# A change to a kernel

A Trainium2 kernel in raw Bass. Each change is traced through the code before it is run; then its result is given, and at the end why.

## The inputs

From the reference program:

~~~python
kernel_name = 'mk_flamingo_gated_d2_seqx_r2_d05e49'
~~~

The reference program's inputs, by name, type and shape:

~~~text
x: float32 [2, 2048, 512]
ctx_1024: float32 [2, 77, 512]
mask_BxS2_bf0: bool [2, 77]
g_xattn: float32 [2]
g_ffn: float32 [2]
L0_xattn_W: float32 [512, 512]
L0_xattn_b: float32 [512]
L0_ffn_w_up: float32 [2048, 512]
L0_ffn_w_down: float32 [512, 2048]
L1_xattn_Wq: float32 [512, 512]
L1_xattn_bq: float32 [512]
L1_xattn_Wkv: float32 [512, 1024]
L1_xattn_bkv: float32 [1024]
L1_xattn_Wout: float32 [512, 512]
L1_xattn_bout: float32 [512]
L1_ffn_gate_w: float32 [2048, 512]
L1_ffn_up_w: float32 [2048, 512]
L1_ffn_down_w: float32 [512, 2048]
L1_ffn_s_in: float32 [1]
L1_ffn_s_in_down: float32 [1]
~~~

## The kernel

This version passes the check below. Parts that the changes do not touch are left out, as marked.

~~~python
import numpy as np
import concourse.bass as bass
from concourse import mybir
from contextlib import ExitStack
F32, F16, BF16, F8 = mybir.dt.float32, mybir.dt.float16, mybir.dt.bfloat16, mybir.dt.float8e4
U8, U16, U32 = mybir.dt.uint8, mybir.dt.uint16, mybir.dt.uint32
ALU = mybir.AluOpType
ACT = mybir.ActivationFunctionType
AX = mybir.AxisListType
P = 128
B, S, D = 2, 2048, 512
M = 77
F = 2048
KD = D // P
KF = F // P
TILES = 4
T = TILES * P
GROUPS = B * S // T
HEADS, HD = 16, 32
HC = P // HD
NC = HEADS // HC
BLOCK = 16
PIECES = F * D // (P * F)
LN_EPS, RMS_EPS = 1e-5, 1e-8
FP4_MAX, FP8_MAX = 6.0, 448.0
SHRINK = 2.0 ** -14
ROUND8 = 1.5 * 2.0 ** 20
FP4_PIECES = [(n, i) for n in range(3) for i in range(PIECES)]
QUANT_PARTS = 5
# ... lines 30 to 32 left out
LATE_QUANT, LATE_DOWN, LATE_OUT = 2, (4, 5, 6, 7), 8
# ... lines 34 to 36 left out
UPS_A = 8
UP_AT = {T2_AT + 1 + i: i for i in range(UPS_A)}
VAR4_AT = TILES * NC + 1
X4_STEPS = {VAR4_AT + 2: (0, 1), VAR4_AT + 3: (2,), VAR4_AT + 4: (3,), VAR4_AT + 5: (4,)}
STEPS = max(TILES * NC + 10, T2_AT + 1 + UPS_A)
CHUNKS = F // D
UP_SLOTS = TILES * CHUNKS
TILE_AT = (1, 6, 11, 16)
TANH_UNITS = 4
GU_AT = {TILE_AT[t] + n: 4 * t + n for t in range(TILES) for n in range(4)}
QUANT_SLOTS = [TILE_AT[t] + 4 for t in range(TILES - 1)]
UPS_AT = {0: (8,), 1: (9,), 2: (10,), 3: (11,), 5: (12, 13, 14, 15)}
FILL_AT = {
# ... lines 50 to 55 left out
SLOT_MS, SLOT_RS = {5: 0, 10: 1}, {6: 0, 10: 1}
# ... lines 57 to 59 left out
SLOT_Q = TILE_AT[-1] + 4
SLOT_LOAD, SLOT_STORE0, STORE1_AT = 17, SLOT_Q, LATE_OUT + 1
SLOT_STATS1, SLOT_NORM1 = SLOT_Q, SLOT_Q + 2
X4_AT = {0: (0, 1), 1: (2,), 2: (3,), 3: (4,)}
LAST_QUANT_AT = {SLOT_Q: 0, SLOT_Q + 1: 1, SLOT_Q + 3: 2, SLOT_Q + 4: 3}
DOWN4_FIRST, DOWN4_LAST = {QUANT_SLOTS[1]: 0}, {QUANT_SLOTS[2]: 1, SLOT_Q: 2}
OUT4_AT = {TILE_AT[3] + 2: 1, SLOT_Q + NC: 2}
SLOTS = SLOT_Q + NC + 1
TAIL_PARTS = ((0, 1), (2,), (3,), (4,))
PREP_SLOTS = SLOT_STATS1
PREPS = [(m, q) for m in range(len(FP4_PIECES)) for q in range(2, QUANT_PARTS)]
PREP_AT = {s: PREPS[len(PREPS) * s // PREP_SLOTS:len(PREPS) * (s + 1) // PREP_SLOTS] for s in range(PREP_SLOTS)}
POOL_MS = {UPS_A + 5: 0, UP_SLOTS: 1}
ROOT4_AFTER = UPS_A - 2
HT_AFTER = {3: 0, 4: 1, 6: 2, 8: 3}
WT_AT = [16 * (TILES * min(m, 2 * PIECES) + max(m - 2 * PIECES, 0)) for m in range(len(FP4_PIECES) + 1)]
WT_DONE = WT_AT[-1]
RADD = bass.bass_isa.ReduceOp.add
RMAX = bass.bass_isa.ReduceOp.max
def build(nc, x, ctx_t, ctx_n, mask, gates, s_in_r, w0, w0_t, b0_c, w_up_t, w_dn_t, wq, bq_c, wkv, bk_c,
          bv_r, wout, bout_r, gate_w, up_w, down_w, out):
    with ExitStack() as ctx:
        def sb(name, shape, dt):
            return ctx.enter_context(nc.sbuf_tensor(name, shape, dt))
        w_up = sb("w_up", [P, KD, F], F8)
        w_dn = sb("w_dn", [P, KF, D], F8)
        w_gate = sb("w_gate", [P, KD, F], BF16)
        w_gup = sb("w_gup", [P, KD, F], BF16)
        w_down = sb("w_down", [P, KF, D], BF16)
        w_q = [sb(f"w_q{i}", [P, KD, D], F16) for i in range(2)]
        w_o = [sb(f"w_o{i}", [P, KD, D], F16) for i in range(2)]
# ... lines 91 to 102 left out
        def cols(name, n):
            return sb(name, [P, n], F32)
# ... lines 105 to 119 left out
        def f16_at(at, *dims):
            return region[:, at:at + dims[0] * dims[1]].rearrange("p (a b) -> p a b", a=dims[0])
# ... lines 122 to 125 left out
        def f32_at(at, n):
            return region[:, at:at + 2 * n].bitcast(F32)
# ... lines 128 to 155 left out
        pair = sb("pair", [P, 2, F], F16)
        code_all, hq = pair[:, 0, :], pair[:, 1, :].bitcast(BF16)
        spare = pair[:, :, :].rearrange("p r f -> p (r f)").bitcast(F32)
        xqt = sb("xqt", [P, TILES, KD, P], BF16)
        hqt = sb("hqt", [P, KF, P], BF16)
        th = sb("th", [P, 2, D], F32)
        NB = F // BLOCK
        amax, sc, ex, sr = (cols(n, NB) for n in ("amax", "sc", "ex", "sr"))
        sc_b = sb("sc_b", [P, 2 * NB], BF16)
        flat_down, flat_hqt = (a[:, :, :].rearrange("p a d -> p (a d)") for a in (w_down, hqt))
        last_t = xqt[:, :, :, :].rearrange("p t k c -> p (t k) c")
        xqt_rows = xqt[:, :, :, :].rearrange("p t k c -> p t (k c)")
        NW = PIECES * NB
        kept_w = [a[:, at:at + 2 * NW].bitcast(F32) for a, at in ((flat_down, 0), (flat_down, 2 * NW), (flat_hqt, 0))]
        scale_w = [a[:, at:at + 2 * NW] for a, at in ((flat_down, 4 * NW), (flat_down, 6 * NW), (flat_hqt, 2 * NW))]
        kept = [kept_w[n][:, i * NB:(i + 1) * NB] for n, i in FP4_PIECES]
        scale_b = [scale_w[n][:, 2 * i * NB:2 * (i + 1) * NB] for n, i in FP4_PIECES]
        piece_in = (hid[:, :], x3[:, :, :].rearrange("p t d -> p (t d)"))
        ct = xb[:, 0:2, :].rearrange("p a d -> p (a d)")[:, 0:KD * B * M].rearrange("p (k n) -> p k n", k=KD)
        et = g32[:, :, :].rearrange("p a d -> p (a d)")[:, 0:KD * B * M].rearrange("p (k n) -> p k n", k=KD)
        mask_b = xqt_rows[0:1, 2, :].bitcast(U8)[:, 0:B * M].rearrange("p (b m) -> p b m", b=B)
        w0_s = stage_w[:, 0:2048].rearrange("p (k d) -> p k d", k=KD)
        w0t_s = stage_w[:, 2048:4096].rearrange("p (k d) -> p k d", k=KD)
        wkv_s = stage_w[:, 4096:8192].rearrange("p (k d) -> p k d", k=KD)
        spare_w = spare.rearrange("p (k d) -> p k d", k=KD)
        hid_w = hid[:, :].rearrange("p (k d) -> p k d", k=KD)
        bank = [ctx.enter_context(nc.psum_tensor(f"bank{i}", [P, D], F32)) for i in range(8)]
        names = ("pool_step pool_const dve_step loaded_small loaded_w0 loaded_w0t loaded_b0 loaded_kv loaded_q "
                 "loaded_o loaded_up loaded_dn loaded_piece0 loaded_piece1 split wout_hi wout_lo ctx_psum ctx_done tern_part tern_done wsum_all "
                 "wmax_part wmax_all piece_read piece_codes wt_done last_turn0 last_turn1 tanh_done").split()
        per = dict(xin=32, var1=2, var2=1, var3=1, var4=2, rstd1=2, rstd2=1, rstd3=1, rstd4=2,
                   xn1=4, xn2=4, xn3=4, tr1=4, tr2=4, tr3=4, xh1=4, xh2=4, xh3=4, xl1=4, xl2=4, xl3=4,
                   sc1=4, nm1=4, ex1=4, p1t=4, p1h=4, p1l=4, o1=4, x1=4,
                   up=16, g32=16, hh=16, hl=16, sq=16, ms=2, rms=2, ht_even=64, ht_odd=64, dn=4, x2=4,
                   qp=4, q32=4, qh=4, ql=4, sc3=16, nm3=16, p3=16, p3t=16, p3h=16,
                   p3l=16, o3=16, on3=4, ott=4, oth=4, otl=4, out3=4, x3=4,
                   xq=2, xqt=32, gu=16, th=16, gate=16, hg=TANH_UNITS, hid=16, hq=4, hqt=64, dn4=4,
                   out4=4, stored=32)
        ahead = dict(stored=per["stored"])
        sm = {n: ctx.enter_context(nc.semaphore("p_" + n)) for n in names}
        sg = {n: ctx.enter_context(nc.semaphore("g_" + n)) for n in per}
        def tile_at(n, lag):
            t, c = divmod(n - lag, NC)
            return t if c == NC - 1 and 0 <= t < TILES else None
        def tile1_at(n, lag):
            return START1.index(n - lag) if n - lag in START1 else None
        def state_bank(stage, t):
            return bank[t % 2 + (4 if stage == 2 and t >= 2 else 0)]
        def want_ht(eng, g, t):
            want(eng, ("ht_even", "ht_odd")[t % 2], g, 32 * (t // 2 + 1))
        def want(eng, name, g, k=None):
            eng.wait_ge(sg[name], g * per[name] + (per[name] if k is None else k) + ahead.get(name, 0))
        x_g_ap = x.rearrange("b (g t p) d -> g b p t d", t=TILES // B, p=P)
        out_g_ap = out.rearrange("b (g t p) d -> g b p t d", t=TILES // B, p=P)
        block = ctx.enter_context(nc.Block())
        @block.sync
        def _(sp):
            def load(dst, src, name):
                sp.dma_start(dst, src).then_inc(sm[name], 16)
            def load_x(g):
                for b in range(B):
                    sp.dma_start(xin[:, 2 * b:2 * b + 2, :], x_g_ap[g, b]).then_inc(sg["xin"], 16)
            def chunks(w, k):
                return w.rearrange("(k p) d -> p k d", k=k)
            def load_piece(dst, n, i, m):
                name = f"loaded_piece{m % 2}"
                w = (gate_w, up_w, down_w)[n]
                if n < 2:
                    load(dst.rearrange("p (c d) -> p c d", c=TILES),
                         w.rearrange("(c p) d -> p c d", p=P)[:, TILES * i:TILES * (i + 1), :], name)
                else:
                    load(dst, w[i * P:(i + 1) * P, :], name)
# ... lines 228 to 241 left out
            for i in range(2):
                load(stage_dn[i].rearrange("p (k d) -> p k d", k=KF // 2),
                     chunks(w_dn_t, KF)[:, i * KF // 2:(i + 1) * KF // 2, :], "loaded_dn")
            sp.wait_ge(sm["ctx_psum"], 3)
            load(stage_w.rearrange("p (k f) -> p k f", k=KD), chunks(w_up_t, KD), "loaded_up")
            load_x(0)
            sp.wait_ge(sm["split"], 1)
            for m, (n, i) in enumerate(FP4_PIECES):
                if m < 2:
                    sp.wait_ge(sm["ctx_done"], 2)
                else:
                    sp.wait_ge(sm["wmax_part"], m - 1)
                load_piece(piece_in[m % 2], n, i, m)
            def turn(m):
                n, i = FP4_PIECES[m]
                sp.wait_ge(sm["piece_codes"], m + 1)
                if n == 2:
                    sp.dma_start_transpose(w_down[:, :, i * P:(i + 1) * P], hq[:, :]).then_inc(sm["wt_done"], 16)
                else:
                    for t in range(TILES):
                        c = TILES * i + t
                        sp.dma_start_transpose((w_gate, w_gup)[n][:, :, c * P:(c + 1) * P],
                                               hq[:, t * D:(t + 1) * D]).then_inc(sm["wt_done"], 16)
            def turn_ht(g, t):
                done = ("ht_even", "ht_odd")[t % 2]
                for i, made in enumerate(("hh", "hl")):
                    want(sp, made, g, CHUNKS * (t + 1))
                    if t >= 2 and i == 0:
                        want(sp, "dn", g, t - 1)
                    sp.dma_start_transpose(ht[i][:, t % 2], hn[i][:, t % 2]).then_inc(sg[done], 16)
            for m, (n, i) in enumerate(FP4_PIECES):
                if m < 2:
                    sp.wait_ge(sm["wmax_part"], len(FP4_PIECES) - 1 + m)
                else:
                    sp.wait_ge(sm["piece_read"], m - 1)
                load_piece(piece_in[m % 2], n, i, m)
                if m >= 2:
                    turn(m - 2)
                if m in HT_AFTER:
                    turn_ht(0, HT_AFTER[m])
            for m in (-2, -1):
                turn(len(FP4_PIECES) + m)
            def turn_x(g, h):
                want(sp, "xq", g, h + 1)
                if h:
                    want(sp, "xqt", g, 16)
                sp.dma_start_transpose(xqt[:, 2 * h:2 * h + 2].rearrange("p t k c -> p (t k) c"),
                                       hq[:, 2 * h * D:2 * (h + 1) * D]).then_inc(sg["xqt"], 16)
            def turn_h(g, t):
                want(sp, "hq", g, t + 1)
                if t:
                    want(sp, "dn4", g, t)
                sp.dma_start_transpose(hqt[:, :, :], hq[:, :]).then_inc(sg["hqt"], 16)
            def turn_last(g, a):
                want(sp, "hq", g, TILES + a)
                want(sp, "gu", g)
                sp.dma_start_transpose(last_t[:, a * KF // 2:(a + 1) * KF // 2, :],
                                       hq[:, 2 * a * D:2 * (a + 1) * D]).then_inc(sm[f"last_turn{a}"], 16)
            def turns(g, g1):
                turn_x(g, 0)
# ... lines 302 to 320 left out
        def _(pool):
# ... lines 322 to 330 left out
            pool.wait_ge(sm["tern_part"], 2)
            eng.tensor_tensor(wsum[:, 1:2], wsum[:, 1:2], wsum[:, 2:3], ALU.add).then_inc(sm["pool_step"], 1)
            pool.wait_ge(sm["pool_step"], 4)
            for i in (1, 0):
# ... lines 335 to 337 left out
            def root(stage, g):
                want(pool, f"var{stage}", g)
                eng.tensor_tensor(rstd[:, 0, :], ve[:, 0, :], powers[:, 0, :], ALU.pow).then_inc(sg[f"rstd{stage}"], 1)
            def root1(g, a):
                want(pool, "var1", g, a + 1)
                ts = slice(2 * a, 2 * a + 2)
                eng.tensor_tensor(rstd[:, 0, ts], ve[:, 0, ts], powers[:, 0, ts], ALU.pow).then_inc(sg["rstd1"], 1)
            def root4(g, a):
                want(pool, "var4", g, a + 1)
                eng.tensor_tensor(rstd[:, 1, 2 * a:2 * a + 2], ve[:, 1, 2 * a:2 * a + 2], powers[:, 0, 0:2],
                                  ALU.pow).then_inc(sg["rstd4"], 1)
            def phase_a(g3, g1):
                if g1 is not None:
                    root1(g1, 1)
                    want(pool, "var2", g1)
                    eng.tensor_tensor(sdev[:, :, :], ve2[:, :, :], powers[:, :, :], ALU.pow).then_inc(sg["rstd2"], 1)
                if g3 is not None:
                    root4(g3, 0)
            def phase_b(g, s4):
                for s in range(UP_SLOTS):
                    t, n = divmod(s, CHUNKS)
                    ns = slice(n * D, (n + 1) * D)
                    want(pool, "hh", g, s + 1)
                    if t >= 2 and n == 0:
                        want_ht(pool, g, t - 2)
                    eng.tensor_tensor(hn[1][:, t % 2, ns], g32[:, s % 2, :], hn[0][:, t % 2, ns],
                                      ALU.subtract).then_inc(sg["hl"], 1)
                    if s4 is not None and s == ROOT4_AFTER:
                        root4(s4, 1)
                    if s + 1 in POOL_MS:
                        a = POOL_MS[s + 1]
                        want(pool, "ms", g, a + 1)
                        ts = slice(2 * a, 2 * a + 2)
                        eng.tensor_tensor(rms[:, ts], ms[:, ts], powers[:, 1, ts], ALU.pow).then_inc(sg["rms"], 1)
                root(3, g)
                if g + 1 < GROUPS:
                    root1(g + 1, 0)
                for c in range(NC):
                    want(pool, "qh", g, c + 1)
                    eng.tensor_tensor(qt[1][:, c, :], q32[:, c % 2, :], qt[0][:, c, :],
                                      ALU.subtract).then_inc(sg["ql"], 1)
            root1(0, 0)
            phase_a(None, 0)
            pool.wait_ge(sm["wmax_all"], 3)
            eng.partition_all_reduce(red[:, 2:5], wmax[:, :], P, RMAX).then_inc(sm["wsum_all"], 1)
            phase_b(0, None)
# ... lines 384 to 390 left out
        def _(act):
            eng = nc.scalar
            act.wait_ge(sm["loaded_small"], 4 * 16)
            eng.activation(tg[:, :], gate_in[:, :], ACT.Tanh).then_inc(sm["tanh_done"], 1)
            act.wait_ge(sm["loaded_o"], 16)
            eng.activation(w_o[0][:, :, :], spare_w, ACT.Copy).then_inc(sm["wout_hi"], 1)
            dump = w_down[:, :, :].rearrange("p k d -> p (k d)")
            act.wait_ge(sm["loaded_dn"], 2 * 16)
            for i in range(2):
                eng.activation(dump[:, i * F * KD // 2:(i + 1) * F * KD // 2], stage_dn[i], ACT.Abs,
                               accum_out=wsum[:, 1 + i:2 + i]).then_inc(sm["tern_part"], 1)
            act.wait_ge(sm["loaded_up"], 16)
            act.wait_ge(sm["tern_part"], 2)
            eng.activation(dump, stage_w, ACT.Abs, accum_out=wsum[:, 0:1]).then_inc(sm["tern_part"], 1)
            def x_hi(stage, g, t):
                want(act, f"tr{stage}", g, t + 1)
                eng.activation(xt[0][:, :, t * P:(t + 1) * P],
                               state_bank(stage, t)[:, :].rearrange("p (k t) -> p k t", k=KD),
                               ACT.Copy).then_inc(sg[f"xh{stage}"], 1)
            def stage1(g, n):
                if (u := tile1_at(n, 1)) is not None:
# ... lines 412 to 416 left out
                if (u := tile1_at(n, 4)) is not None:
                    want(act, "p1t", g, u + 1)
                    eng.activation(pt1[0][:, u % 2, :], bank[u % 2][0:M, P:2 * P], ACT.Copy).then_inc(sg["p1h"], 1)
                if n == T2_AT + 1:
                    for t in range(TILES):
                        x_hi(2, g, t)
            def up(g, s):
                t, n = divmod(s, CHUNKS)
                want(act, "up", g, s + 1)
                if s >= 2:
                    want(act, "hl", g, s - 1)
                eng.activation(g32[:, s % 2, :], bank[s % 2][:, :], ACT.Gelu).then_inc(sg["g32"], 1)
                if t >= 2 and n == 0:
                    want_ht(act, g, t - 2)
                eng.activation(hn[0][:, t % 2, n * D:(n + 1) * D], bank[s % 2][:, :], ACT.Gelu).then_inc(sg["hh"], 1)
                want(act, "g32", g, s + 1)
                eng.activation(sq[:, :], g32[:, s % 2, :], ACT.Square,
                               accum_out=ssq[:, t, n:n + 1]).then_inc(sg["sq"], 1)
            def tanh4(g, u):
                want(act, "gate", g, u + 1)
                if u >= 2:
                    want(act, "hid", g, u - 1)
                eng.activation(th[:, u % 2, :], bank[4][:, :], ACT.Tanh, scale=half_cg[:, :]).then_inc(sg["th"], 1)
            def silu4(g, u):
                want(act, "gate", g, u + 1)
                if u >= 2:
                    want(act, "hid", g, u - 1)
                eng.activation(th[:, u % 2, :], bank[4][:, :], ACT.Silu, scale=cg[:, :]).then_inc(sg["th"], 1)
            def query(g, c):
                want(act, "qp", g, c + 1)
                if c >= 2:
                    want(act, "ql", g, c - 1)
                eng.activation(q32[:, c % 2, :], bank[2 + c % 2][:, :], ACT.Identity,
                               bias=bq[:, c:c + 1]).then_inc(sg["q32"], 1)
                eng.activation(qt[0][:, c, :], bank[2 + c % 2][:, :], ACT.Identity,
                               bias=bq[:, c:c + 1]).then_inc(sg["qh"], 1)
            def powers_of(g, n):
                want(act, "nm3", g, n + 1)
                if n >= 2:
                    want(act, "p3t", g, n - 1)
                t, c = divmod(n, NC)
                for j in range(HC):
                    h = HC * c + j
                    last = eng.activation(p3[:, n % 2, j, :], bank[4 + n % 2][:, j * M:(j + 1) * M], ACT.Exp,
                                          bias=nm3[:, n % 2, j:j + 1], accum_out=rs3[:, t % 2, h:h + 1])
                last.then_inc(sg["p3"], 1)
            def attend(g, n):
                if 2 <= n <= TILES * NC + 1:
# ... lines 465 to 468 left out
                    eng.activation(pt3[0][0:M, m % 2], bank[6 + m % 2][0:M, :].rearrange("p (h t) -> p h t", h=HC),
                                   ACT.Copy).then_inc(sg["p3h"], 1)
                if 0 < n < TILES * NC:
                    powers_of(g, n)
                t = tile_at(n, 6)
                if t is not None:
# ... lines 475 to 477 left out
                    eng.activation(ot[0], bank[3][:, :].rearrange("p (k t) -> p k t", k=KD),
                                   ACT.Copy).then_inc(sg["oth"], 1)
            def load_x(g):
                want(act, "x2", g - 1)
                for b in range(B):
                    eng.dma_start(xin[:, 2 * b:2 * b + 2, :], x_g_ap[g, b]).then_inc(sg["xin"], 16)
            def store(g, b):
                want(act, "out4", g, 2 * b + 2)
                eng.dma_start(out_g_ap[g, b], x3[:, 2 * b:2 * b + 2, :]).then_inc(sg["stored"], 16)
            def phase_a(g3, g1):
                for n in range(STEPS):
                    if g1 is not None:
                        stage1(g1, n)
                    if g3 is not None:
                        attend(g3, n)
                    if g3 and n == STORE1_AT:
                        store(g3 - 1, 1)
                    if g1 is not None and n in UP_AT:
                        up(g1, UP_AT[n])
            def phase_b(g, s4):
                for s in range(SLOTS):
                    if s4 is not None and s in GU_AT:
                        (tanh4 if GU_AT[s] < TANH_UNITS else silu4)(s4, GU_AT[s])
                    for u in UPS_AT.get(s, ()):
                        up(g, u)
                    if s == SLOT_LOAD and g + 1 < GROUPS:
                        load_x(g + 1)
                    for t in T3_AT.get(s, ()):
                        x_hi(3, g, t)
                    if s == SLOT_STORE0 and s4 is not None:
                        store(s4, 0)
                    if s == SLOT_Q + NC - 1:
                        powers_of(g, 0)
                    if SLOT_Q <= s < SLOT_Q + NC:
                        query(g, s - SLOT_Q)
# ... lines 513 to 524 left out
        def _(dve):
            eng = nc.vector
            steps = [0]
            def done(ins):
                steps[0] += 1
                ins.then_inc(sm["dve_step"], 1)
            def settle():
                dve.wait_ge(sm["dve_step"], steps[0])
            def split(hi, lo, src):
                done(eng.tensor_copy(hi, src))
                settle()
                done(eng.tensor_tensor(lo, src, hi, ALU.subtract))
# ... lines 537 to 562 left out
            settle()
            eng.tensor_tensor(w_q[1][:, :, :], hid_w, w_q[0][:, :, :], ALU.subtract).then_inc(sm["split"], 1)
            dve.wait_ge(sm["loaded_kv"], 5 * 16)
            dve.wait_ge(sm["tanh_done"], 1)
            for b in range(B):
                done(eng.tensor_scalar(sq[0:M, :], x3[0:M, b, :], tg[0:M, 0:1], None, ALU.mult))
# ... lines 569 to 599 left out
            for n, i, w, name, stages in ((1, 1, w_dn, "loaded_dn", stage_dn), (2, 0, w_up, "loaded_up", [stage_w])):
                dve.wait_ge(sm[name], 16 * len(stages))
                dve.wait_ge(sm["wsum_all"], n)
                done(eng.tensor_scalar(thr[:, i:i + 1], red[:, i:i + 1], 0.5 / (F * D), None, ALU.mult))
# ... lines 604 to 614 left out
            def tile_stats(stage, g, src, t):
                done(eng.bn_stats(stats[:, 1 if stage == 4 else 0, t, :], src[:, t, :]))
            def norm_stats(stage, g, tiles=range(TILES)):
                s = 1 if stage == 4 else 0
                ts = slice(tiles[0], tiles[-1] + 1)
                settle()
                for t in tiles:
                    done(eng.bn_aggr(mv[:, s, t, :], stats[:, s, t, :]))
                settle()
                dst = ve2[:, 0, ts] if stage == 2 else ve[:, s, ts]
                if stage == 2:
                    done(eng.tensor_copy(ve2[:, 1, :], mv[:, 0, :, 1]))
                    settle()
                eng.tensor_scalar(dst, mv[:, s, ts, 1], LN_EPS, None, ALU.add).then_inc(sg[f"var{stage}"], 1)
            def norm(stage, g, src, tiles=range(TILES)):
                want(dve, f"rstd{stage}", g, 1 + tiles[0] // 2 if stage == 1 else None)
# ... lines 631 to 645 left out
            def x_lo(stage, g, t):
                want(dve, f"xh{stage}", g, t + 1)
                sl = slice(t * P, (t + 1) * P)
                eng.tensor_tensor(xt[1][:, :, sl], state_bank(stage, t)[:, :].rearrange("p (k t) -> p k t", k=KD),
                                  xt[0][:, :, sl], ALU.subtract).then_inc(sg[f"xl{stage}"], 1)
            def stats1(g):
                want(dve, "xin", g)
                for t in (0, 1):
                    tile_stats(1, g, xin, t)
                norm_stats(1, g, (0, 1))
            def stage1(g, n):
# ... lines 657 to 674 left out
                if (u := tile1_at(n, 5)) is not None:
                    settle()
                    want(dve, "o1", g, u + 1)
                    eng.scalar_tensor_tensor(xin[:, u, :], bank[u % 2][:, :], rr1[:, u:u + 1],
                                             xin[:, u, :], ALU.mult, ALU.add).then_inc(sg["x1"], 1)
                if (u := tile1_at(n, 6)) is not None:
                    want(dve, "x1", g, u + 1)
# ... lines 682 to 689 left out
            def mean_square(g, a):
                ts = slice(2 * a, 2 * a + 2)
                want(dve, "sq", g, UP_SLOTS // 2 * (a + 1))
                done(eng.tensor_reduce(ms[:, ts], ssq[:, ts, :], AX.X, ALU.add))
                settle()
                eng.tensor_scalar(ms[:, ts], ms[:, ts], 1.0 / F, None, ALU.mult).then_inc(sg["ms"], 1)
            def root_scale(g, a):
                ts = slice(2 * a, 2 * a + 2)
                want(dve, "rms", g, a + 1)
                done(eng.tensor_scalar(rr2[:, ts], rms[:, ts], RMS_EPS, None, ALU.add))
                settle()
                done(eng.reciprocal(rr2[:, ts], rr2[:, ts]))
                settle()
                done(eng.tensor_scalar(rr2[:, ts], rr2[:, ts], tg[:, 2:3], None, ALU.mult))
                settle()
            def down2(g, t):
                want(dve, "dn", g, t + 1)
                eng.scalar_tensor_tensor(xb[:, t, :], bank[2 + t % 2][:, :], rr2[:, t:t + 1], xin[:, t, :],
                                         ALU.mult, ALU.add).then_inc(sg["x2"], 1)
            def down2_stats(g, t):
                down2(g, t)
                want(dve, "x2", g, t + 1)
                tile_stats(3, g, xb, t)
            def block_scales(peaks, sc, ex, sr, sc_b, scale, gain):
                settle()
                done(eng.tensor_scalar(sc, peaks, scale, FP8_MAX, ALU.mult, ALU.min))
# ... lines 716 to 731 left out
                done(eng.tensor_scalar(sr, sr, gain, None, ALU.mult))
            def quantise(src, scale, gain, parts, last, piece=None, tiles=range(TILES)):
                nt = len(tiles)
                bs, fs = (slice(tiles[0] * n, (tiles[0] + nt) * n) for n in (NB // 4, D))
                peaks, sc_, ex_, sr_ = (a[:, bs] for a in (amax, sc, ex, sr))
                sc_b_ = sc_b[:, 2 * bs.start:2 * bs.stop]
                if piece is not None:
                    sr_, sc_b_ = kept[piece], scale_b[piece]
                code, hq_ = code_all[:, fs], hq[:, fs]
                tops = src.bitcast(BF16).rearrange("p (n two) -> p n two", two=2)[:, :, 1]
                blocks = src.rearrange("p (b j) -> p b j", j=BLOCK)
                nb = NB // 4 * nt
                if 0 in parts:
                    done(eng.tensor_reduce(peaks, blocks, AX.X, ALU.max, apply_absolute_value=True))
                if 1 in parts:
                    block_scales(peaks, sc_, ex_, sr_, sc_b_, scale, gain)
                if 2 in parts:
                    settle()
                    done(eng.tensor_tensor(blocks, blocks, sr_.unsqueeze(2).to_broadcast([P, nb, BLOCK]), ALU.mult))
                if 3 in parts:
                    settle()
                    top = FP4_MAX * SHRINK
                    ins = eng.tensor_scalar(code, tops, top, -top, ALU.min, ALU.max)
                    if piece is not None:
                        ins.then_inc(sm["piece_read"], 1)
                        dve.wait_ge(sm["piece_read"], piece + 1)
                    else:
                        done(ins)
                        settle()
                    done(eng.tensor_scalar(code.bitcast(U16), code.bitcast(U16), 0.5, 2.0 ** -9, ALU.add, ALU.mult))
                    settle()
                    done(eng.tensor_scalar(code.bitcast(U16), code.bitcast(U16), 2.0 ** 9, None, ALU.mult))
                if 4 in parts:
                    settle()
                    pairs, hq_pairs = (a.rearrange("p (b i two) -> p b i two", i=BLOCK // 2, two=2) for a in (code, hq_))
                    wide = sc_b_.rearrange("p (b two) -> p b two", two=2).unsqueeze(2).to_broadcast([P, nb, BLOCK // 2, 2])
                    eng.tensor_tensor(hq_pairs, pairs, wide, ALU.mult).then_inc(last, 1)
            def x4(g, a):
                want(dve, "rstd4", g, a + 1)
                for t in (2 * a, 2 * a + 1):
                    done(eng.tensor_scalar(xb[:, t, :], x3[:, t, :], mv[:, 1, t, 0:1], rstd[:, 1, t:t + 1],
                                           ALU.subtract, ALU.mult))
                settle()
            def quant_x4(g, a, parts):
                src = xb[:, 2 * a:2 * a + 2, :].rearrange("p t d -> p (t d)")
                quantise(src, x_sc[:, :], x_g[:, :], parts, sg["xq"], tiles=(2 * a, 2 * a + 1))
            def hidden(g, u, buf=hid):
                n = u % 4
                want(dve, "th", g, u + 1)
                eng.scalar_tensor_tensor(th[:, u % 2, :], th[:, u % 2, :], 1.0, bank[4][:, :], ALU.add,
                                         ALU.mult).then_inc(sg["hg"], 1)
                want(dve, "hg", g, u + 1)
                want(dve, "gu", g, u + 1)
                eng.tensor_tensor(buf[:, n * D:(n + 1) * D], th[:, u % 2, :], bank[5][:, :], ALU.mult).then_inc(sg["hid"], 1)
            def hidden_whole(g, u, buf=hid):
                n = u % 4
                want(dve, "th", g, u + 1)
                want(dve, "gu", g, u + 1)
                eng.tensor_tensor(buf[:, n * D:(n + 1) * D], th[:, u % 2, :], bank[5][:, :], ALU.mult).then_inc(sg["hid"], 1)
            def quant4(g, t, parts, buf=hid):
                want(dve, "hid", g, 4 * t + 4)
                if QUANT_PARTS - 1 in parts:
                    if t:
                        want(dve, "hqt", g, 16 * t)
                    else:
                        want(dve, "xqt", g)
                scale, gain = (h_sc, h_g) if 4 * t < TANH_UNITS else (hs_sc, hs_g)
                quantise(buf[:, :], scale[:, :], gain[:, :], parts, sg["hq"])
            def out4(g, t, b=7):
                want(dve, "dn4", g, t + 1)
                eng.scalar_tensor_tensor(x3[:, t, :], bank[b][:, :], kd[:, :], x3[:, t, :], ALU.mult,
                                         ALU.add).then_inc(sg["out4"], 1)
            def prepare(m, q):
                n, i = FP4_PIECES[m]
                if q == PREPS[0][1]:
                    if i == 0:
                        block_scales(kept_w[n], th[:, 0, :], th[:, 1, :], kept_w[n], scale_w[n],
                                     wsc[:, n:n + 1], wg[:, n:n + 1])
                    j = len(FP4_PIECES) + m
                    dve.wait_ge(sm[f"loaded_piece{m % 2}"], 16 * (j // 2 + 1))
                if q == QUANT_PARTS - 1 and m:
                    dve.wait_ge(sm["wt_done"], WT_AT[m])
                quantise(piece_in[m % 2], None, None, [q], sm["piece_codes"], m)
            def row_max(g, n):
                want(dve, "sc3", g, n + 1)
                eng.tensor_reduce(nm3[:, n % 2, :], bank[4 + n % 2][:, 0:HC * M].rearrange("p (h m) -> p h m", h=HC),
                                  AX.X, ALU.max, negate=True).then_inc(sg["nm3"], 1)
            def attend(g, n):
                t = tile_at(n, 5)
                if t is not None:
                    want(dve, "o3", g, NC * t + NC)
# ... lines 823 to 846 left out
                if t is not None:
# ... lines 848 to 850 left out
                    eng.scalar_tensor_tensor(x3[:, t, :], bank[3][:, :], tg[:, 1:2], xb[:, t, :],
                                             ALU.mult, ALU.add).then_inc(sg["x3"], 1)
                    want(dve, "x3", g, t + 1)
                    tile_stats(4, g, x3, t)
# ... lines 855 to 860 left out
            def phase_a(g3, g1):
                for n in range(STEPS):
                    if g1 is not None and n == T2_AT + 1:
                        x_lo(2, g1, 0)
                    if g3 is not None:
                        attend(g3, n)
                    if g3 and n == LATE_QUANT:
                        quant4(g3 - 1, TILES - 1, (4,))
                    if g3 and n == LATE_OUT:
                        out4(g3 - 1, TILES - 1, 3)
                    if g1 is not None:
                        stage1(g1, n)
            def phase_b(g, s4):
                if s4 is not None:
                    norm_stats(4, s4, (2, 3))
                for s in range(SLOTS):
                    if s in SLOT_DOWN2[:-1] and s4 is None:
                        down2_stats(g, SLOT_DOWN2.index(s))
                    if s == SLOT_DOWN2[-1]:
                        down2_stats(g, TILES - 1)
                        norm_stats(3, g)
                    if s == SLOT_NORM3:
                        norm(3, g, xb)
                    if s4 is not None and s in X4_AT:
                        if 0 in X4_AT[s]:
                            x4(s4, 1)
                        elif s in GU_AT:
                            hidden(s4, GU_AT[s])
                        quant_x4(s4, 1, X4_AT[s])
                    for t in T3_AT.get(s - 1, ()):
                        x_lo(3, g, t)
                    if s4 is not None and s in GU_AT and s not in X4_AT:
                        (hidden if GU_AT[s] < TANH_UNITS else hidden_whole)(s4, GU_AT[s])
                    if s == SLOT_STATS1 and g + 1 < GROUPS:
                        stats1(g + 1)
                    if s == SLOT_NORM1 and g + 1 < GROUPS:
                        norm(1, g + 1, xin, (0, 1))
                    if s == SLOT_Q + NC - 1:
                        row_max(g, 0)
                        row_max(g, 1)
                    if s4 is None:
                        if s in SLOT_MS:
                            mean_square(g, SLOT_MS[s])
                        for m, q in PREP_AT.get(s, []):
                            prepare(m, q)
                    if s4 is not None:
                        if s in QUANT_SLOTS:
                            t = QUANT_SLOTS.index(s)
                            quant4(s4, t, (0, 1))
                            if s in SLOT_MS:
                                mean_square(g, SLOT_MS[s])
                            quant4(s4, t, (2,))
                        if s in SLOT_DOWN2[:-1]:
                            down2_stats(g, SLOT_DOWN2.index(s))
                        if s in LAST_QUANT_AT:
                            quant4(s4, TILES - 1, (LAST_QUANT_AT[s],))
                        if s in QUANT_SLOTS:
                            if t == 1:
                                out4(s4, 0)
                            quant4(s4, t, (3, 4))
                        if s in OUT4_AT:
                            out4(s4, OUT4_AT[s])
                    if s in SLOT_RS:
                        root_scale(g, SLOT_RS[s])
            def block_maxima(m):
                n, i = FP4_PIECES[m]
                dve.wait_ge(sm[f"loaded_piece{m % 2}"], 16 * (m // 2 + 1))
                eng.tensor_reduce(kept[m], piece_in[m % 2].rearrange("p (b j) -> p b j", j=BLOCK),
                                  AX.X, ALU.max, apply_absolute_value=True).then_inc(sm["wmax_part"], 1)
            stats1(0)
            norm(1, 0, xin, (0, 1))
            for n in range(STEPS):
# ... lines 933 to 935 left out
                if n % 2 == 0 and n // 2 < len(FP4_PIECES):
                    block_maxima(n // 2)
            dve.wait_ge(sm["wmax_part"], len(FP4_PIECES))
            for n in range(3):
                eng.tensor_reduce(wmax[:, n:n + 1], kept_w[n], AX.X, ALU.max).then_inc(sm["wmax_all"], 1)
            dve.wait_ge(sm["wsum_all"], 3)
            def scalar(out, a, b, op, c=None, op1=None):
                done(eng.tensor_scalar(out, a, b, c, op, op1) if op1 is not None else eng.tensor_scalar(out, a, b, None, op))
                settle()
# ... lines 945 to 958 left out
            scalar(hs_sc[:, :], kap_s[:, :], 1 / FP4_MAX, ALU.mult)
            scalar(hs_g[:, :], kap_s[:, :], SHRINK, ALU.mult)
            scalar(kap[:, :], half_cg[:, :], inv[:, 1:2], ALU.mult)
            scalar(kap[:, :], kap[:, :], s_in[:, 1:2], ALU.mult)
            scalar(h_sc[:, :], kap[:, :], 1 / FP4_MAX, ALU.mult)
            scalar(h_g[:, :], kap[:, :], SHRINK, ALU.mult)
            scalar(kd[:, :], inv[:, 2:3], tg[:, 3:4], ALU.mult)
            phase_b(0, None)
            dve.wait_ge(sm["piece_read"], len(FP4_PIECES))
            dve.wait_ge(sm["wt_done"], WT_DONE)
            for g in range(GROUPS - 1):
                phase_a(g, g + 1)
                phase_b(g + 1, g)
            g = GROUPS - 1
            phase_a(g, None)
            norm_stats(4, g, (2, 3))
            x4(g, 1)
            bufs = (hid, xin[:, :, :].rearrange("p t d -> p (t d)"))
            def quant_tail(t, parts):
                want(dve, "hid", g, 4 * t + 4)
                if QUANT_PARTS - 1 in parts:
                    if t:
                        want(dve, "hqt", g, 16 * t)
                    else:
                        want(dve, "xqt", g)
                quantise(bufs[t % 2], hs_sc[:, :], hs_g[:, :], parts, sg["hq"])
            def quant_last(a, parts):
                want(dve, "hid", g, 4 * TILES - 2 + 2 * a)
                if QUANT_PARTS - 1 in parts:
                    want(dve, "hqt", g, 16 * (TILES - 1))
                quantise(bufs[1][:, 2 * a * D:2 * (a + 1) * D], hs_sc[:, :], hs_g[:, :], parts, sg["hq"],
                         tiles=(2 * a, 2 * a + 1))
# ... lines 991 to 1005 left out
        def _(pe):
            mm, tr = nc.tensor.matmul, nc.tensor.transpose
            def product(out, pairs):
                for n, (lhs, rhs) in enumerate(pairs):
                    last = mm(out, lhs, rhs, start=(n == 0), stop=(n == len(pairs) - 1))
                return last
# ... lines 1012 to 1073 left out
            def up(g, s, halves=(0, 1)):
                t, n = divmod(s, CHUNKS)
                if 0 not in halves:
                    pass
                elif s < 2:
                    want(pe, "xl2", g, s + 1)
                else:
                    want(pe, "hh", g, s - 1)
                    if n == 0 and t >= 2:
                        want(pe, "xl2", g, t + 1)
                ts = slice(t * P, (t + 1) * P)
                for h in halves:
                    for k in range(h * KD // 2, (h + 1) * KD // 2):
                        for i in range(2):
                            last = mm(bank[s % 2][:, :], xt[i][:, k, ts], w_up[:, k, n * D:(n + 1) * D],
                                      start=(k == 0 and i == 0), stop=(k == KD - 1 and i == 1))
                if 1 in halves:
                    last.then_inc(sg["up"], 1)
# ... lines 1092 to 1121 left out
            def down4(g, t):
                want(pe, *(("out4", g, t) if t else ("p3l", g)))
                want(pe, "hqt", g, 16 * (t + 1))
                product(bank[7][:, :], [(hqt[:, k, :], w_down[:, k, :]) for k in range(KF)]).then_inc(sg["dn4"], 1)
            def late_down(g, q):
                if q == 0:
                    want(pe, "qh", g + 1)
                    want(pe, "hqt", g)
                for k in range(4 * q, 4 * q + 4):
                    last = mm(bank[3][:, :], hqt[:, k, :], w_down[:, k, :], start=(k == 0), stop=(k == KF - 1))
                if q == 3:
                    last.then_inc(sg["dn4"], 1)
            def query(g, c):
                if c >= 2:
                    want(pe, "qh", g, c - 1)
                else:
                    want(pe, "x2", g, c + 3)
                cs = slice(c * P, (c + 1) * P)
                product(bank[2 + c % 2][:, :],
                        [pr for k in range(KD) for pr in ((w_q[0][:, k, cs], xt[0][:, k, :]),
                                                          (w_q[0][:, k, cs], xt[1][:, k, :]),
                                                          (w_q[1][:, k, cs], xt[0][:, k, :]))]).then_inc(sg["qp"], 1)
# ... lines 1144 to 1202 left out
            def phase_a(g3, g1):
                for n in range(STEPS):
                    if g3 is not None:
                        attend(g3, n)
                    if g1 is not None:
                        stage1(g1, n)
                    if g3 and n in LATE_DOWN:
                        late_down(g3 - 1, LATE_DOWN.index(n))
            def phase_b(g, s4):
                for s in range(SLOTS):
                    if s4 is not None and s in GU_AT:
                        gate_up(s4, GU_AT[s])
                    if s4 is not None and s in DOWN4_FIRST:
                        down4(s4, DOWN4_FIRST[s])
                    for kind, k, halves in FILL_AT.get(s, ()):
                        if kind == "up":
                            up(g, k, halves)
                        else:
                            down(g, *divmod(k, 4), s4 is None, halves)
                    for t in T3_AT.get(s, ()):
                        x_t(3, g, t)
                    if s == SLOT_Q + NC - 1:
                        scores(g, 0)
                        scores(g, 1)
                    if SLOT_Q <= s < SLOT_Q + NC:
                        if s == SLOT_Q:
                            want(pe, "xl3", g)
                        query(g, s - SLOT_Q)
                    if s4 is not None and s in DOWN4_LAST:
                        down4(s4, DOWN4_LAST[s])
            phase_a(None, 0)
            phase_b(0, None)
            pe.wait_ge(sm["piece_codes"], len(FP4_PIECES))
            pe.wait_ge(sm["wt_done"], WT_DONE)
            for g in range(GROUPS - 1):
                phase_a(g, g + 1)
                phase_b(g + 1, g)
            g = GROUPS - 1
            phase_a(g, None)
            for u in range(4 * TILES):
                gate_up(g, u)
                if u >= 2 * 4 and u % 4 == 1:
                    down4(g, u // 4 - 2)
# ... lines 1246 to 1252 left out
def kernel(x, ctx_1024, mask_BxS2_bf0, g_xattn, g_ffn, L0_xattn_W, L0_xattn_b, L0_ffn_w_up, L0_ffn_w_down,
# ... lines 1254 to 1257 left out
    def rows(a, n):
        return np.broadcast_to(a, (n,) + a.shape)
    def by_chunk(a):
        return a.reshape(KD, P).T
# ... lines 1262 to 1275 left out
    ins, args = {}, {}
    for name, a in arrays.items():
        a = np.ascontiguousarray(a)
        ins[f"in_{name}"] = a
        args[name] = nc.dram_tensor(f"in_{name}", a.shape, mybir.dt.from_np(a.dtype), kind="ExternalInput").ap()
    out = nc.dram_tensor("out_x", (B, S, D), F32, kind="ExternalOutput").ap()
# ... lines 1282 to 1284 left out
~~~

## The check

Each version is built for the chip and then run in the instruction-level simulator with its race detector on. The run must end, and the outputs must be finite and agree with the reference within bounds. A version can fail by a data race, a semaphore race, a deadlock, NaN or inf, wrong values, a read of memory that it has not written, or a refusal by the build. The simulator fills memory that was never written with NaN and refuses most reads of bytes that still belong to an earlier tile.

## Change 1, to the kernel above

~~~diff
--- before.py
+++ after.py
@@ -67,7 +67,8 @@
 SLOTS = SLOT_Q + NC + 1
 TAIL_PARTS = ((0, 1), (2,), (3,), (4,))
 PREP_SLOTS = SLOT_STATS1
-PREPS = [(m, q) for m in range(len(FP4_PIECES)) for q in range(2, QUANT_PARTS)]
+PREPS = [(m, q) for step in range(len(FP4_PIECES) + 1) for m, q in ((step, 2), (step - 1, 4), (step, 3))
+         if 0 <= m < len(FP4_PIECES)]
 PREP_AT = {s: PREPS[len(PREPS) * s // PREP_SLOTS:len(PREPS) * (s + 1) // PREP_SLOTS] for s in range(PREP_SLOTS)}
 POOL_MS = {UPS_A + 5: 0, UP_SLOTS: 1}
 ROOT4_AFTER = UPS_A - 2
@@ -164,6 +165,7 @@
         sc_b = sb("sc_b", [P, 2 * NB], BF16)
         flat_down, flat_hqt = (a[:, :, :].rearrange("p a d -> p (a d)") for a in (w_down, hqt))
         last_t = xqt[:, :, :, :].rearrange("p t k c -> p (t k) c")
+        hq_piece = (hq, xqt[:, :, :, :].rearrange("p t k c -> p (t k c)"))
         xqt_rows = xqt[:, :, :, :].rearrange("p t k c -> p t (k c)")
         NW = PIECES * NB
         kept_w = [a[:, at:at + 2 * NW].bitcast(F32) for a, at in ((flat_down, 0), (flat_down, 2 * NW), (flat_hqt, 0))]
@@ -182,7 +184,7 @@
         bank = [ctx.enter_context(nc.psum_tensor(f"bank{i}", [P, D], F32)) for i in range(8)]
         names = ("pool_step pool_const dve_step loaded_small loaded_w0 loaded_w0t loaded_b0 loaded_kv loaded_q "
                  "loaded_o loaded_up loaded_dn loaded_piece0 loaded_piece1 split wout_hi wout_lo ctx_psum ctx_done tern_part tern_done wsum_all "
-                 "wmax_part wmax_all piece_read piece_codes wt_done last_turn0 last_turn1 tanh_done").split()
+                 "wmax_part wmax_all piece_read piece_steps piece_rounded piece_codes wt_done last_turn0 last_turn1 tanh_done").split()
         per = dict(xin=32, var1=2, var2=1, var3=1, var4=2, rstd1=2, rstd2=1, rstd3=1, rstd4=2,
                    xn1=4, xn2=4, xn3=4, tr1=4, tr2=4, tr3=4, xh1=4, xh2=4, xh3=4, xl1=4, xl2=4, xl3=4,
                    sc1=4, nm1=4, ex1=4, p1t=4, p1h=4, p1l=4, o1=4, x1=4,
@@ -255,13 +257,14 @@
             def turn(m):
                 n, i = FP4_PIECES[m]
                 sp.wait_ge(sm["piece_codes"], m + 1)
+                codes = hq_piece[m % 2]
                 if n == 2:
-                    sp.dma_start_transpose(w_down[:, :, i * P:(i + 1) * P], hq[:, :]).then_inc(sm["wt_done"], 16)
+                    sp.dma_start_transpose(w_down[:, :, i * P:(i + 1) * P], codes).then_inc(sm["wt_done"], 16)
                 else:
                     for t in range(TILES):
                         c = TILES * i + t
                         sp.dma_start_transpose((w_gate, w_gup)[n][:, :, c * P:(c + 1) * P],
-                                               hq[:, t * D:(t + 1) * D]).then_inc(sm["wt_done"], 16)
+                                               codes[:, t * D:(t + 1) * D]).then_inc(sm["wt_done"], 16)
             def turn_ht(g, t):
                 done = ("ht_even", "ht_odd")[t % 2]
                 for i, made in enumerate(("hh", "hl")):
@@ -494,12 +497,20 @@
                         store(g3 - 1, 1)
                     if g1 is not None and n in UP_AT:
                         up(g1, UP_AT[n])
+            def round_piece(m):
+                act.wait_ge(sm["piece_steps"], m + 1)
+                codes = code_all.bitcast(U16)
+                eng.activation(codes, codes, ACT.Copy, scale=2.0 ** 9).then_inc(sm["piece_rounded"], 1)
             def phase_b(g, s4):
                 for s in range(SLOTS):
                     if s4 is not None and s in GU_AT:
                         (tanh4 if GU_AT[s] < TANH_UNITS else silu4)(s4, GU_AT[s])
                     for u in UPS_AT.get(s, ()):
                         up(g, u)
+                    if s4 is None:
+                        for m, q in PREP_AT.get(s, []):
+                            if q == 3:
+                                round_piece(m)
                     if s == SLOT_LOAD and g + 1 < GROUPS:
                         load_x(g + 1)
                     for t in T3_AT.get(s, ()):
@@ -738,6 +749,8 @@
                 if piece is not None:
                     sr_, sc_b_ = kept[piece], scale_b[piece]
                 code, hq_ = code_all[:, fs], hq[:, fs]
+                if piece is not None:
+                    hq_ = hq_piece[piece % 2]
                 tops = src.bitcast(BF16).rearrange("p (n two) -> p n two", two=2)[:, :, 1]
                 blocks = src.rearrange("p (b j) -> p b j", j=BLOCK)
                 nb = NB // 4 * nt
@@ -758,11 +771,18 @@
                     else:
                         done(ins)
                         settle()
-                    done(eng.tensor_scalar(code.bitcast(U16), code.bitcast(U16), 0.5, 2.0 ** -9, ALU.add, ALU.mult))
-                    settle()
-                    done(eng.tensor_scalar(code.bitcast(U16), code.bitcast(U16), 2.0 ** 9, None, ALU.mult))
+                    ins = eng.tensor_scalar(code.bitcast(U16), code.bitcast(U16), 0.5, 2.0 ** -9, ALU.add, ALU.mult)
+                    if piece is not None:
+                        ins.then_inc(sm["piece_steps"], 1)
+                    else:
+                        done(ins)
+                        settle()
+                        done(eng.tensor_scalar(code.bitcast(U16), code.bitcast(U16), 2.0 ** 9, None, ALU.mult))
                 if 4 in parts:
-                    settle()
+                    if piece is not None:
+                        dve.wait_ge(sm["piece_rounded"], piece + 1)
+                    else:
+                        settle()
                     pairs, hq_pairs = (a.rearrange("p (b i two) -> p b i two", i=BLOCK // 2, two=2) for a in (code, hq_))
                     wide = sc_b_.rearrange("p (b two) -> p b two", two=2).unsqueeze(2).to_broadcast([P, nb, BLOCK // 2, 2])
                     eng.tensor_tensor(hq_pairs, pairs, wide, ALU.mult).then_inc(last, 1)
@@ -809,8 +829,8 @@
                                      wsc[:, n:n + 1], wg[:, n:n + 1])
                     j = len(FP4_PIECES) + m
                     dve.wait_ge(sm[f"loaded_piece{m % 2}"], 16 * (j // 2 + 1))
-                if q == QUANT_PARTS - 1 and m:
-                    dve.wait_ge(sm["wt_done"], WT_AT[m])
+                if q == QUANT_PARTS - 1 and m > 1:
+                    dve.wait_ge(sm["wt_done"], WT_AT[m - 1])
                 quantise(piece_in[m % 2], None, None, [q], sm["piece_codes"], m)
             def row_max(g, n):
                 want(dve, "sc3", g, n + 1)
~~~

### Trace

1. Hunks in the diff's order.
   - `PREPS` is reordered to `(step, 2), (step - 1, 4), (step, 3)`.
   - `hq_piece` pairs `hq` with flattened `xqt`.
   - The semaphores `piece_steps` and `piece_rounded` are added.
   - `turn` on SP transposes from `hq_piece[m % 2]`.
   - ACT gains `round_piece`, which scales `code_all` viewed as U16 by 2.0 ** 9, called in `phase_b` after the slot's `up` calls when `s4 is None`.
   - `quantise` chooses its `hq_` by piece.
   - For pieces, the final DVE multiply of part 3 is dropped, and part 4 waits on `piece_rounded`.
   - `prepare` waits for `WT_AT[m - 1]` when m > 1, in place of `WT_AT[m]` when m is nonzero.

2. Sizes of the schedule. PIECES = 2048 * 512 / (128 * 2048) = 4, so `FP4_PIECES` has 12 entries and the new `PREPS` has 36.
   - `PREPS` begins (0,2), (0,3), (1,2), (0,4), (1,3), (2,2), (1,4), (2,3). It ends (11,2), (10,4), (11,3), (11,4).
   - SLOT_Q = 16 + 4 = 20, so PREP_SLOTS = 20 and slot s takes entries 36s//20 to 36(s+1)//20.
   - Slot 0 holds (0,2). Slot 1 holds (0,3), (1,2). Slot 2 holds (0,4), (1,3). Slot 3 holds (2,2), (1,4). Slot 19 holds entries 34 and 35, (11,3) and (11,4).
   - Every piece still gets parts 2, 3, 4 in that order. `q == PREPS[0][1]` is still q == 2, so `block_scales` and the load wait stay at part 2.

3. Operands. `xqt` is [128, 4, 4, 128] BF16, 2048 elements per partition, the same as `hq`. The slice `codes[:, t * D:(t + 1) * D]` therefore has the old shape. ACT's U16 operand is SBUF to SBUF, and ScalarE computes in fp32 internally. A multiple of 512 not above 65535 is exact there, so values and memory access raise no fault here.

4. Is `code_all` safe with one copy? DVE (m,3) writes it after (m-1,4) in `PREPS`.
   - Part 3 of piece m begins with `settle()`, which waits for the last `done` instruction, while part 4 increments `piece_codes` through `last`. (m,3) then rewrites `code` right after (m-1,4) read it.
   - Both are on the in-order DVE queue, and the hazard is write after read. The page on the Vector engine says the next op does not start until the pipe empties, with the stated danger being read after write.
   - The old order also put part 4 of one piece close to part 3 of the next. Whether this fails is left open.

5. Is `xqt` free as a code buffer? `mask_b` sits in its row 2, but that is setup data. The lines that read it are left out.
   - The first odd part 4 is (1,4) in slot 3 of the first `phase_b`.
   - Later, `turn_x(0, 0)` writes `xqt` only after `want(sp, "xq", g, h + 1)`. DVE produces that after `dve.wait_ge(sm["wt_done"], WT_DONE)`. That wait orders the last piece transpose before the reuse.

6. Does `WT_AT[m - 1]` identify the right transposes? For m = 2 the wait is wt_done >= WT_AT[1] = 64, meaning the four transposes of `turn(0)`, which read `hq`.
   - `turn(1)` needs only `piece_codes` >= 2, given by (1,4). It also needs `piece_read` >= 2 for its iteration, given by (1,3). Both precede (2,4).
   - So the transposes of pieces 0 and 1 may be in flight together on one semaphore. The DMA page of the Trainium skill warns that two DMAs in flight sharing a semaphore can fill a wait before the earlier one has landed.
   - Increments of `turn(1)` might then meet the wait meant for `turn(0)`. The old `WT_AT[m]` was the total of everything issued by then. This is a possible semaphore race, provided execution reaches (2,4).

7. Can execution reach it? The new dependence goes from DVE to ACT and back, so ACT's order matters. In `phase_b(0, None)` ACT does `for u in UPS_AT.get(s, ()): up(g, u)` first, and `UPS_AT[0]` is (8,).
   - Slot 0 has no part 3, so the first `round_piece(0)` is in slot 1, behind up(8) and up(9).
   - For s = 8, `t, n = divmod(8, 4)` = (2, 0). ACT executes `if t >= 2 and n == 0: want_ht(act, g, t - 2)`, which is ht_even >= 32. `ahead` has no entry for it and g = 0 adds nothing.

8. Who raises ht_even to 32? Only `turn_ht(0, 0)` for this group. SP calls it under `if m in HT_AFTER`, with `HT_AFTER = {3: 0, ...}`.
   - SP's second loop, by hand. m = 0 and 1: waits on `wmax_part` 11 and 12, and loads.
   - m = 2: `piece_read` >= 1, load, then `turn(0)`, which waits for `piece_codes` >= 1.
   - m = 3: `piece_read` >= 2, load, then `turn(1)` with `piece_codes` >= 2, and only then `turn_ht(0, 0)`.

9. Who raises `piece_codes`? Part 4 of `quantise` on DVE.
   - (0,4), in slot 2, now first executes `dve.wait_ge(sm["piece_rounded"], piece + 1)`, so `piece_rounded` >= 1.
   - The only increment is in `round_piece(0)` on ACT, which stands after up(8) in ACT's program.
   - A semaphore wait in ACT's own stream blocks what follows, and the printed ACT loop offers no other path to `round_piece`.

10. The chain closes.
   - ACT up(8) waits for ht_even 32.
   - SP has not reached `turn_ht(0, 0)`, standing in `turn(0)` at `piece_codes` >= 1.
   - DVE stands at (0,4) on `piece_rounded` >= 1.
   - ACT's `round_piece(0)` stands behind up(8).
   - Values at the stop: `piece_steps` = 1, `piece_rounded` = 0, `piece_codes` = 0, `wt_done` = 0, ht_even = 0.

11. Could an earlier transpose satisfy up(8)? `hn[0][:, 0]` is filled by ups 0 to 3 in phase_a, but SP issues `turn_ht` only from the quoted loop. That loop runs after the maxima loads, and later groups go through `turns` after it. Before the change DVE finished codes 0 and 1 without ACT, so SP could reach `turn_ht` while ACT waited in up(8). The added wait is what turns that order into a cycle.

12. Remaining places. Parts for non-pieces keep their three DVE steps and `settle()`, so later groups compute as before. The load for piece m+1 needs `piece_read` >= m, which (m-1,3) gives before DVE waits at (m+1,2). That handoff alone would not block.

13. Weighing. The cycle among ACT, SP and DVE is fixed by program order and met on every schedule at the first pieces. The shared count on `wt_done` from step 6 is real in the code, but it lies behind (0,4), which would never complete. The forecast is that the run will stop with the engines waiting on each other.

Verdict before the run: it deadlocks (chance of passing: 2 in 100).

### Result

The version deadlocked.

~~~text
DeadlockException: Deadlock detected!
simulate(): machine quiescent with 46 timeline(s) still parked — deadlock:
  core 0 I-1024: parked on SemWait { wait: SyncWait { sync_type: semaphore, id: 168, ant_name: Some("g_ht_even"), wait_mode: sem_ge_imm, wait_value: Some(32), wait_reg: None }, receive_overhead_ns: 8 }
  core 0 I-106: parked on SemWait { wait: SyncWait { sync_type: semaphore, id: 127, ant_name: Some("p_piece_codes"), wait_mode: sem_ge_imm, wait_value: Some(1), wait_reg: None }, receive_overhead_ns: 0 }
  core 0 I-4141: parked on SemWait { wait: SyncWait { sync_type: semaphore, id: 126, ant_name: Some("p_piece_rounded"), wait_mode: sem_ge_imm, wait_value: Some(1), wait_reg: None }, receive_overhead_ns: 7 }
  core 0 I-489: parked on SemWait { wait: SyncWait { sync_type: semaphore, id: 163, ant_name: Some("g_hh"), wait_mode: sem_ge_imm, wait_value: Some(9), wait_reg: None }, receive_overhead_ns: 8 }
  core 0 I-8786: parked on SemWait { wait: SyncWait { sync_type: semaphore, id: 163, ant_name: Some("g_hh"), wait_mode: sem_ge_imm, wait_value: Some(9), wait_reg: None }, receive_overhead_ns: 29 }
[cut]
~~~

## Trying a fix

Step 10's cycle: g_ht_even 32 holds ACT in up(8), p_piece_codes 1 holds SP, p_piece_rounded 1 holds DVE; the message is cut. ACT must round pieces 0 and 1 first. Step 6's wt_done race needs SP to wait between turns; the single code_all needs piece_codes.

~~~diff
--- before.py
+++ after.py
@@ -73,5 +73,5 @@
 POOL_MS = {UPS_A + 5: 0, UP_SLOTS: 1}
 ROOT4_AFTER = UPS_A - 2
-HT_AFTER = {3: 0, 4: 1, 6: 2, 8: 3}
+HT_AFTER = {3: 0, 4: 1, 6: 2, 7: 3}
 WT_AT = [16 * (TILES * min(m, 2 * PIECES) + max(m - 2 * PIECES, 0)) for m in range(len(FP4_PIECES) + 1)]
 WT_DONE = WT_AT[-1]
@@ -258,4 +258,6 @@
                 n, i = FP4_PIECES[m]
                 sp.wait_ge(sm["piece_codes"], m + 1)
+                if m:
+                    sp.wait_ge(sm["wt_done"], WT_AT[m])
                 codes = hq_piece[m % 2]
                 if n == 2:
@@ -503,4 +505,7 @@
                 eng.activation(codes, codes, ACT.Copy, scale=2.0 ** 9).then_inc(sm["piece_rounded"], 1)
             def phase_b(g, s4):
+                if s4 is None:
+                    for m in (0, 1):
+                        round_piece(m)
                 for s in range(SLOTS):
                     if s4 is not None and s in GU_AT:
@@ -510,5 +515,5 @@
                     if s4 is None:
                         for m, q in PREP_AT.get(s, []):
-                            if q == 3:
+                            if q == 3 and m > 1:
                                 round_piece(m)
                     if s == SLOT_LOAD and g + 1 < GROUPS:
@@ -764,4 +769,6 @@
                 if 3 in parts:
                     settle()
+                    if piece:
+                        dve.wait_ge(sm["piece_codes"], piece)
                     top = FP4_MAX * SHRINK
                     ins = eng.tensor_scalar(code, tops, top, -top, ALU.min, ALU.max)
~~~

Rounds 0 and 1 now precede up(8), so turn(1) and turn_ht(0, 0) can follow; round 2 in slot 4 precedes up(12). Each turn waits for the previous one, so later wt_done counts are ordered. Because (6,4) moved from slot 11 to 12, turn_ht(0, 3) now follows turn(5), whose codes come in slot 10. The left-out SLOT_DOWN2, FILL_AT and uses of xqt remain the risk; passing is more likely than not. Chance of passing: 77 in 100.

The patched version passed the check.

The run confirms that the patched version passes; it was not run on a chip. It cures the cycle but adds order: SP's wait gives up the overlap of successive pieces' transposes that change 1 allowed, where one `wt_done` semaphore for each parity of m would do by the printed lines. "ACT must round pieces 0 and 1 first" is too strong: by the printed code `turn_ht(0, 0)` ahead of `turn(0)` would also break this cycle. The `HT_AFTER` move guessed at left-out `SLOT_DOWN2`; it, the `piece_codes` wait and SP's wait were not tested alone.

## Why change 1 failed

The rule comes from the code: each queue waits in program order, so a wait never ends if its only incrementer depends, through other queues, on an instruction that stands behind that wait. Before the change, part 4 of piece 0 waited only on DVE's own `settle()`, and that of piece 1 also on `turn(0)`, so `piece_codes` reached 2 without ACT. A chip would hang too; the hang page names unsatisfiable semaphore waits as a usual cause.

The trace in hindsight. Steps 7 to 10 decided it, and the run agrees with their chain.

Step 4 left the overwrite of `code` after (m-1,4) open and omitted the Vector page's caveat that an op that is not held starts earlier. Its comparison with the old order misleads: there part 2 of piece m stood between the two, and the `settle()` of part 3 waited for it; now (m,2) is issued before (m-1,4). The patched version waits for `piece_codes` there; no run settles whether that was needed.

Step 6's shared `wt_done` count was not reached, since (0,4) never completes. It is a race by the code at (11,4): the increments of `turn(10)` were ordered neither after DVE's wait for `WT_AT[10]` nor after those of `turn(9)` that it counts. In the patched version SP issues each turn after the previous one has landed, so they come after the counted ones.

Step 5's mask reads and step 11's `turns` rest partly on left-out lines.

To carry over. When part of one queue's chain moves to another queue and the first waits for it (here DVE for ACT), follow the waits that already stand ahead of the new instruction there, through every queue that serves them (here SP), and check that none of these must first wait for the moved part's result.
